# First hand-synchronised version of a fused cross-attention and ternary feed-forward block on five engines

A Trainium2 kernel in raw Bass, reviewed for correctness before it was run.

## The reference

~~~python
import numpy as np
import jax
import jax.numpy as jnp
def _softmax(x, axis=-1):
    return jax.nn.softmax(x, axis=axis)
def _gelu(x):
    return jax.nn.gelu(x, approximate=True)
def _silu(x):
    return jax.nn.silu(x)
def _sigmoid(x):
    return jax.nn.sigmoid(x)
def _layernorm(x, axis=-1, eps=1e-05):
    m = jnp.mean(x, axis=axis, keepdims=True)
    v = jnp.var(x, axis=axis, keepdims=True)
    return (x - m) / jnp.sqrt(v + eps)
def _scatter_add(tgt, idx, src, axis=0):
    return tgt.at[idx].add(src)
def _segment_sum(src, seg, n):
    return jax.ops.segment_sum(src, seg, n)
kernel_name = 'mk_xattn_ffn_d1_seqx_r8_9e84fe'
def setup_inputs(seed: int=0):
    np.random.seed(seed)
    _w = jnp.asarray
    def _rec_inputs():
        import jax
        import jax.numpy as jnp
        _rk = jax.random.key(seed)
        x = -0.0003929 + 0.9999 * jax.random.normal(jax.random.fold_in(_rk, 1), (4, 256, 256), jnp.float32)
        _lenS = 256 - jax.random.randint(jax.random.fold_in(_rk, 7), (4,), 0, max(1, 256 // 4) + 1, jnp.int32)
        _lenS2 = 256 - jax.random.randint(jax.random.fold_in(_rk, 8), (4,), 0, max(1, 256 // 4) + 1, jnp.int32)
        _ctx_1024P = jax.random.normal(jax.random.fold_in(_rk, 11), (4, 16, 128), jnp.float32)
        _ctx_1024c = jax.random.dirichlet(jax.random.fold_in(_rk, 511), 0.3 * jnp.ones((16,), jnp.float32), (4, 256))
        _ctx_1024t = jnp.einsum('bsk,bkd->bsd', _ctx_1024c, _ctx_1024P)
        _ctx_1024t = _ctx_1024t * jax.lax.rsqrt(jnp.mean(jnp.square(_ctx_1024t)) + 1e-12) * 0.953939
        ctx_1024 = 0.000227908 + 0.99994 * (_ctx_1024t + 0.3 * jax.random.normal(jax.random.fold_in(_rk, 611), (4, 256, 128), jnp.float32))
        return (x, ctx_1024)
    x, ctx_1024 = _rec_inputs()
    def _L0_xattn_setup():
        import jax, jax.numpy as jnp
        import numpy as np
        EPS = 1e-05
        def rmsnorm(x, g, eps=EPS):
            var = jnp.mean(jnp.square(x), axis=-1, keepdims=True)
            return x * jax.lax.rsqrt(var + eps) * g
        key = jax.random.key(seed)
        ks = jax.random.split(key, 8)
        B, Sq, Skv = (2, 512, 64)
        dim, cdim, H, D = (256, 128, 16, 128)
        inner = H * D
        s = lambda f: 1.0 / np.sqrt(f)
        return {'hidden_states': jax.random.normal(ks[0], (B, Sq, dim), jnp.float32), 'encoder_hidden_states': jax.random.normal(ks[1], (B, Skv, cdim), jnp.float32), 'Wq': jax.random.normal(ks[2], (dim, inner), jnp.float32) * s(dim), 'Wk': jax.random.normal(ks[3], (cdim, inner), jnp.float32) * s(cdim), 'Wv': jax.random.normal(ks[4], (cdim, inner), jnp.float32) * s(cdim), 'Wo': jax.random.normal(ks[5], (inner, dim), jnp.float32) * s(inner), 'gq': jnp.ones((D,), jnp.float32), 'gk': jnp.ones((D,), jnp.float32)}
    _L0_xattn_all = _L0_xattn_setup()
    _L0_xattn_in = {k: v for k, v in _L0_xattn_all.items() if k in ('Wq', 'Wk', 'Wv', 'Wo', 'gq', 'gk')}
    del _L0_xattn_all
    def _L0_ffn_setup():
        import jax, jax.numpy as jnp
        import numpy as np
        DIM = 256
        HIDDEN = 1024
        GROUP = 64
        def _ternary_weight(w, group_size):
            wb = w.astype(jnp.bfloat16)
            wg = wb.reshape(-1, group_size)
            scale = jnp.clip(jnp.mean(jnp.abs(wg), axis=-1, keepdims=True), 1e-08, None)
            q = jnp.clip(jnp.round(wg / scale), -1.0, 1.0)
            qs = (q * scale).reshape(w.shape).astype(w.dtype)
            return w + jax.lax.stop_gradient(qs - w)
        def _rms_norm(x):
            eps = jnp.asarray(jnp.finfo(x.dtype).eps, x.dtype)
            ms = jnp.mean(jnp.square(x), axis=-1, keepdims=True)
            return x * jax.lax.rsqrt(ms + eps)
        key = jax.random.key(seed)
        k_x, k_fc, k_proj = jax.random.split(key, 3)
        x = jax.random.normal(k_x, (4, 512, DIM), dtype=jnp.float32)
        W_fc = jax.random.normal(k_fc, (HIDDEN, DIM), dtype=jnp.float32) / np.sqrt(DIM)
        W_proj = jax.random.normal(k_proj, (DIM, HIDDEN), dtype=jnp.float32) / np.sqrt(HIDDEN)
        return {'x': x, 'W_fc': W_fc, 'W_proj': W_proj}
    _L0_ffn_all = _L0_ffn_setup()
    _L0_ffn_in = {k: v for k, v in _L0_ffn_all.items() if k in ('W_fc', 'W_proj')}
    del _L0_ffn_all
    return {'x': x, 'ctx_1024': ctx_1024, 'L0_xattn_Wq': _L0_xattn_in['Wq'], 'L0_xattn_Wk': _L0_xattn_in['Wk'], 'L0_xattn_Wv': _L0_xattn_in['Wv'], 'L0_xattn_Wo': _L0_xattn_in['Wo'], 'L0_xattn_gq': _L0_xattn_in['gq'], 'L0_xattn_gk': _L0_xattn_in['gk'], 'L0_ffn_W_fc': _L0_ffn_in['W_fc'], 'L0_ffn_W_proj': _L0_ffn_in['W_proj']}
def reference(x, ctx_1024, L0_xattn_Wq, L0_xattn_Wk, L0_xattn_Wv, L0_xattn_Wo, L0_xattn_gq, L0_xattn_gk, L0_ffn_W_fc, L0_ffn_W_proj):
    import jax
    import jax.numpy as jnp
    def _L0_xattn_ref(hidden_states, encoder_hidden_states, Wq, Wk, Wv, Wo, gq, gk):
        import jax, jax.numpy as jnp
        import numpy as np
        EPS = 1e-05
        def rmsnorm(x, g, eps=EPS):
            var = jnp.mean(jnp.square(x), axis=-1, keepdims=True)
            return x * jax.lax.rsqrt(var + eps) * g
        B, Sq, _ = hidden_states.shape
        Skv = encoder_hidden_states.shape[1]
        D = gq.shape[0]
        H = Wq.shape[1] // D
        scale = 1.0 / np.sqrt(D)
        q = (hidden_states @ Wq).reshape(B, Sq, H, D)
        k = (encoder_hidden_states @ Wk).reshape(B, Skv, H, D)
        v = (encoder_hidden_states @ Wv).reshape(B, Skv, H, D)
        q = rmsnorm(q, gq)
        k = rmsnorm(k, gk)
        scores = jnp.einsum('bqhd,bkhd->bhqk', q, k) * scale
        attn = jax.nn.softmax(scores, axis=-1)
        out = jnp.einsum('bhqk,bkhd->bqhd', attn, v)
        out = out.reshape(B, Sq, H * D)
        return out @ Wo
    def _L0_ffn_ref(x, W_fc, W_proj):
        import jax, jax.numpy as jnp
        import numpy as np
        DIM = 256
        HIDDEN = 1024
        GROUP = 64
        def _ternary_weight(w, group_size):
            wb = w.astype(jnp.bfloat16)
            wg = wb.reshape(-1, group_size)
            scale = jnp.clip(jnp.mean(jnp.abs(wg), axis=-1, keepdims=True), 1e-08, None)
            q = jnp.clip(jnp.round(wg / scale), -1.0, 1.0)
            qs = (q * scale).reshape(w.shape).astype(w.dtype)
            return w + jax.lax.stop_gradient(qs - w)
        def _rms_norm(x):
            eps = jnp.asarray(jnp.finfo(x.dtype).eps, x.dtype)
            ms = jnp.mean(jnp.square(x), axis=-1, keepdims=True)
            return x * jax.lax.rsqrt(ms + eps)
        w1 = _ternary_weight(W_fc, GROUP)
        h = jnp.einsum('bsd,hd->bsh', x, w1)
        h = jnp.square(jax.nn.relu(h))
        hn = _rms_norm(h)
        w2 = _ternary_weight(W_proj, GROUP)
        return jnp.einsum('bsh,dh->bsd', hn, w2)
    x = x + _L0_xattn_ref(_layernorm(x, axis=-1), ctx_1024, L0_xattn_Wq, L0_xattn_Wk, L0_xattn_Wv, L0_xattn_Wo, L0_xattn_gq, L0_xattn_gk)
    x = x + _L0_ffn_ref(_layernorm(x, axis=-1), L0_ffn_W_fc, L0_ffn_W_proj)
    return x
_drawn_inputs = setup_inputs
def setup_inputs(seed=0):
    import zlib
    import numpy as np
    out = dict(_drawn_inputs(seed))
    spreads = {'L0_xattn_gq': (1.0, 0.2), 'L0_xattn_gk': (1.0, 0.2)}
    factors = {}
    for name, (base, spread) in spreads.items():
        noise = np.random.default_rng([zlib.crc32(name.encode()), seed]).standard_normal(out[name].shape)
        drawn = base * np.exp(spread * noise) if base else spread * noise
        out[name] = jnp.asarray(drawn.astype(out[name].dtype))
    for name, factor in factors.items():
        out[name] = (out[name] * factor).astype(out[name].dtype)
    return out
~~~

## The kernel

A first version; none has passed the check yet.

The kernel computes layer norm, 16-head cross-attention with RMS-normalised queries and keys, a residual, a second layer norm and a ternary-weight feed-forward block in one launch. Near-fp32 accuracy comes from splitting operands into high and low f32r parts and issuing three f32r matmuls. Wv and Wo are folded into one matrix per head, and 32 (batch pair, head) steps are software-pipelined with explicit semaphores. The ternary weights are built on VectorE early on. They are transposed after attention, with ScalarE and VectorE sharing the copies out of PSUM.

~~~python
import concourse.bass as bass
from concourse import mybir
from contextlib import ExitStack
def xattn_ffn(nc, x, ctx, Wq, Wk, Wv, Wo, gq, gk, W_fc, W_proj, out):
    f32 = mybir.dt.float32
    f32r = mybir.dt.float32r
    bf16 = mybir.dt.bfloat16
    ALU = mybir.AluOpType
    ACT = mybir.ActivationFunctionType
    AX = mybir.AxisListType
    P = 128
    B, SQ, DIM = x.shape
    SKV, CD = ctx.shape[1:]
    D = gq.shape[0]
    H = Wq.shape[1] // D
    HID = W_fc.shape[0]
    GROUP = 64
    TOK = B * SQ
    NT = TOK // P
    KC = DIM // P
    HT = HID // P
    HALF = TOK // 2
    QT = SQ // P
    KT = SKV // P
    T4 = HALF // P
    STEPS = 2 * H
    NG = KC * HID // GROUP
    EPS = 1e-5
    EPS_F = 2.0 ** -23
    CLIP = 1.00117176771164e-08
    x_v = x.rearrange("b (t p) d -> p (b t) d", p=P)
    ctx_v = ctx.rearrange("b (t p) d -> p (b t) d", p=P)
    out_v = out.rearrange("b (t p) d -> p (b t) d", p=P)
    es = ExitStack()
    with es:
        def sb(name, shape, dt=f32):
            return es.enter_context(nc.sbuf_tensor(name, shape, dt))
        def sem(name):
            return es.enter_context(nc.semaphore(name))
        xt = sb("xt", [P, NT, DIM])
        ct = sb("ct", [P, NT, CD])
        Wr = sb("Wr", [P, H, KC + 1, D])
        Wvr = sb("Wvr", [P, H, D])
        Wor = sb("Wor", [P, H, DIM])
        gqt = sb("gqt", [P, 1])
        gkt = sb("gkt", [P, 1])
        gg = sb("gg", [P, 1])
        fcr = sb("fcr", [P, HT * DIM])
        pjr = sb("pjr", [P, KC * HID])
        ident = sb("ident", [P, P])
        identb = sb("identb", [P, P], bf16)
        ones = sb("ones", [P, 1])
        mhalf = sb("mhalf", [P, NT])
        stats = sb("stats", [P, NT, 6])
        mv = sb("mv", [P, NT, 2])
        lnv = sb("lnv", [P, NT])
        rstd = sb("rstd", [P, NT])
        xn = sb("xn", [P, NT, DIM])
        xTh = sb("xTh", [P, KC, TOK], f32r)
        xTl = sb("xTl", [P, KC, TOK], f32r)
        cTh = sb("cTh", [P, TOK], f32r)
        cTl = sb("cTl", [P, TOK], f32r)
        ch = sb("ch", [P, NT, CD], f32r)
        cl = sb("cl", [P, NT, CD], f32r)
        WvT = xn[:, :, :].rearrange("p t d -> p (t d)").rearrange("p (h c) -> p h c", h=H)
        WWh = sb("WWh", [P, H, DIM], f32r)
        WWl = sb("WWl", [P, H, DIM], f32r)
        wbits = Wvr[:, :, :].rearrange("p h d -> p (h d)").bitcast(bf16)
        wb = wbits[:, 0:NG * GROUP].rearrange("p (n k) -> p n k", k=GROUP)
        neg = wbits[:, NG * GROUP:2 * NG * GROUP].rearrange("p (n k) -> p n k", k=GROUP)
        w1b = sb("w1b", [P, HT, DIM], bf16)
        w2b = sb("w2b", [P, KC, HID], bf16)
        gsum = sb("gsum", [P, NG])
        gsc = sb("gsc", [P, NG], bf16)
        gth = sb("gth", [P, 2, NG])
        w1T = sb("w1T", [P, KC, HID], f32r)
        w2T = sb("w2T", [P, HT, DIM], f32r)
        Wsh = sb("Wsh", [P, KC + 1, D], f32r)
        Wsl = sb("Wsl", [P, KC + 1, D], f32r)
        ksq = sb("ksq", [P, T4, D])
        ssk = sb("ssk", [P, T4])
        kv = sb("kv", [P, T4])
        rk = sb("rk", [P, T4])
        kn = sb("kn", [P, T4, D])
        kh = sb("kh", [P, HALF], f32r)
        kl = sb("kl", [P, HALF], f32r)
        qsq = sb("qsq", [P, HALF])
        qh = sb("qh", [P, HALF], f32r)
        ql = sb("ql", [P, HALF], f32r)
        qv = sb("qv", [P, T4])
        fq = sb("fq", [P, T4])
        mx = [sb(f"mx{b}", [P, QT]) for b in range(2)]
        nb = [sb(f"nb{b}", [P, QT]) for b in range(2)]
        su = [sb(f"su{b}", [P, QT]) for b in range(2)]
        rs = [sb(f"rs{b}", [P, QT]) for b in range(2)]
        Pr = [sb(f"Pr{b}", [P, QT, SKV]) for b in range(2)]
        PTh = sb("PTh", [P, KT, SQ], f32r)
        PTl = sb("PTl", [P, KT, SQ], f32r)
        Oh = [sb(f"Oh{b}", [P, SQ], f32r) for b in range(2)]
        Ol = [sb(f"Ol{b}", [P, SQ], f32r) for b in range(2)]
        flat3 = "p a b -> p (a b)"
        hr = [Pr[0][:, :, :].rearrange(flat3), Pr[1][:, :, :].rearrange(flat3)]
        hs = [kn[:, :, :].rearrange(flat3), ksq[:, :, :].rearrange(flat3)]
        h4 = [qsq, sb("h41", [P, HALF])]
        fv = sb("fv", [P, NT])
        fr = sb("fr", [P, NT])
        yo = xn
        def bank(name):
            return es.enter_context(nc.psum_tensor(name, [P, 512], f32))
        bA = bank("bA")
        bB = bank("bB")
        bS = [bank("bS0"), bank("bS1")]
        bPT = bank("bPT")
        bO = bank("bO")
        bY = [bank("bY0"), bank("bY1")]
        turn_banks = [bS[0], bS[1], bPT, bO, bY[0], bY[1]]
        s_x = sem("s_x"); s_c = sem("s_c"); s_g = sem("s_g"); s_w = [sem(f"s_w{n}") for n in range(2)]
        s_wv = sem("s_wv"); s_wo = sem("s_wo"); s_fc = sem("s_fc"); s_pj = sem("s_pj")
        s_out = sem("s_out")
        s_const0 = sem("s_const0"); s_const = sem("s_const")
        s_mh = sem("s_mh"); s_gg = sem("s_gg")
        s_st = sem("s_st"); s_mv = sem("s_mv"); s_lnv = sem("s_lnv"); s_rstd = sem("s_rstd"); s_xn = sem("s_xn")
        s_turn = sem("s_turn")
        s_th = sem("s_th"); s_tl = sem("s_tl")
        s_ch = sem("s_ch"); s_cl = sem("s_cl")
        s_wvT = sem("s_wvT"); s_wvc = sem("s_wvc")
        s_ww = sem("s_ww"); s_wwh = sem("s_wwh"); s_wwl = sem("s_wwl")
        s_tern = sem("s_tern"); s_wb = sem("s_wb")
        s_wt = sem("s_wt"); s_wtc = sem("s_wtc")
        k_done = sem("k_done"); q_done = sem("q_done"); kt_done = sem("kt_done"); ssq_done = sem("ssq_done")
        s_done = [sem("s_done0"), sem("s_done1")]
        pt_done = sem("pt_done"); av_done = sem("av_done"); y_done = sem("y_done")
        ksq_done = sem("ksq_done"); qsq_done = sem("qsq_done"); qh_done = sem("qh_done")
        pth_done = sem("pth_done"); kh_done = sem("kh_done"); oh_done = sem("oh_done")
        exp_done = [sem("exp_done0"), sem("exp_done1")]
        red_done = sem("red_done"); kv_done = sem("kv_done"); kn_done = sem("kn_done"); ql_done = sem("ql_done")
        ptl_done = sem("ptl_done"); kl_done = sem("kl_done"); ol_done = sem("ol_done"); qv_done = sem("qv_done")
        mx_done = [sem("mx_done0"), sem("mx_done1")]
        nb_done = [sem("nb_done0"), sem("nb_done1")]
        rec_done = [sem("rec_done0"), sem("rec_done1")]
        rk_done = sem("rk_done"); fq_done = sem("fq_done"); ws_hi = sem("ws_hi"); ws_done = sem("ws_done")
        pn_done = [sem("pn_done0"), sem("pn_done1")]
        x1_done = sem("x1_done")
        f1_done = sem("f1_done"); hr_done = sem("hr_done"); hs_done = sem("hs_done")
        sh_done = sem("sh_done"); sl_done = sem("sl_done"); h4_done = sem("h4_done")
        f2_done = sem("f2_done"); fv_done = sem("fv_done"); fr_done = sem("fr_done"); yo_done = sem("yo_done")
        WWsteps = H // 2
        TURNS_LN = KC * TOK // 512
        TURNS_C = TOK // 512
        sTh = WWh[:, :, :].rearrange("p h d -> p (h d)").rearrange("p (j t) -> p j t", j=HT)
        sTl = WWl[:, :, :].rearrange("p h d -> p (h d)").rearrange("p (j t) -> p j t", j=HT)
        h_banks = [bA, bB, bS[0]]
        f_banks = [[bY[0], bY[1]], [bS[1], bPT]]
        block = es.enter_context(nc.Block())
        @block.sync
        def _(sp):
            HH = 4
            sp.dma_start(ct[:, :, :], ctx_v).then_inc(s_c, 16)
            sp.dma_start(xt[:, :, :], x_v).then_inc(s_x, 16)
            for n, (a, b) in enumerate(((0, HH), (HH, H))):
                sp.dma_start(Wr[:, a:b, KC, :], Wk[:, a * D:b * D].rearrange("p (h d) -> p h d", d=D)).then_inc(s_w[n], 16)
                for c in range(KC):
                    sp.dma_start(Wr[:, a:b, c, :],
                                 Wq[c * P:(c + 1) * P, a * D:b * D].rearrange("p (h d) -> p h d", d=D)).then_inc(s_w[n], 16)
                if n == 0:
                    sp.dma_start(Wvr[:, :, :], Wv.rearrange("p (h d) -> p h d", d=D)).then_inc(s_wv, 16)
                    sp.dma_start(Wor[:, :, :], Wo.rearrange("(h p) n -> p h n", p=P)).then_inc(s_wo, 16)
            sp.dma_start(fcr[:, :].rearrange("p (j d) -> p j d", j=HT),
                         W_fc.rearrange("(j p) d -> p j d", p=P)).then_inc(s_fc, 16)
            sp.dma_start(pjr[:, :].rearrange("p (t h) -> p t h", t=KC),
                         W_proj.rearrange("(t p) h -> p t h", p=P)).then_inc(s_pj, 16)
            for n in range(4):
                sp.wait_ge(yo_done, n + 1)
                sp.dma_start(out_v[:, 2 * n:2 * n + 2, :], yo[:, 2 * n:2 * n + 2, :]).then_inc(s_out, 16)
            sp.wait_ge(s_out, 64)
        @block.gpsimd
        def _(gp):
            gp.memset(mhalf[:, :], -0.5).then_inc(s_mh, 1)
            gp.memset(ones[:, :], 1.0).then_inc(s_const, 1)
            gp.memset(ident[:, :], 0.0).then_inc(s_const0, 1)
            gp.memset(identb[:, :], 0.0).then_inc(s_const0, 1)
            gp.wait_ge(s_const0, 2)
            for m in (ident, identb):
                gp.affine_select(out=m[:, :], in_=m[:, :], compare_op=ALU.not_equal, fill=1.0,
                                 base=0, pattern=[[-1, P]], channel_multiplier=1).then_inc(s_const, 1)
            gp.wait_ge(s_mh, 1)
            def split_w(n, h):
                if not isinstance(n, int) or n >= 1:
                    gp.wait_ge(q_done, n)
                gp.tensor_copy(Wsh[:, :, :], Wr[:, h, :, :]).then_inc(ws_hi, 1)
                gp.wait_ge(ws_hi, n + 1)
                gp.wait_ge(s_mh, 1)
                gp.tensor_tensor(Wsl[:, :, :], Wr[:, h, :, :], Wsh[:, :, :].bitcast(f32),
                                 ALU.subtract).then_inc(ws_done, 1)
            def norm(n, b):
                gp.wait_ge(rec_done[b], n + 1)
                gp.wait_ge(s_mh, 1)
                for t in range(QT):
                    last = gp.tensor_scalar(Pr[b][:, t, :], Pr[b][:, t, :], rs[b][:, t:t + 1], 1.0,
                                            ALU.mult, ALU.mult)
                last.then_inc(pn_done[b], 1)
            def rsqrt_k(n):
                gp.wait_ge(kv_done, n + 1)
                gp.tensor_tensor(rk[:, :], kv[:, :], mhalf[:, 0:T4], ALU.pow).then_inc(rk_done, 1)
            def rsqrt_q(n):
                gp.wait_ge(qv_done, n + 1)
                gp.tensor_tensor(fq[:, :], qv[:, :], mhalf[:, 0:T4], ALU.pow).then_inc(fq_done, 1)
            gp.wait_ge(s_w[0], 48)
            split_w(0, 0)
            gp.wait_ge(s_lnv, 1)
            gp.tensor_tensor(rstd[:, :], lnv[:, :], mhalf[:, :], ALU.pow).then_inc(s_rstd, 1)
            rsqrt_k(0)
            split_w(1, 1)
            rsqrt_q(0)
            norm(0, 0)
            gp.wait_ge(s_w[1], 48)
            def body(i, h2, ahead=True, split=True):
                if ahead:
                    rsqrt_k(i + 1)
                norm(i, 1)
                if split:
                    split_w(i + 2, h2)
                if ahead:
                    rsqrt_q(i + 1)
                    norm(i + 1, 0)
            with gp.Fori(0, H - 2) as i:
                body(i, i + 2)
            body(H - 2, 0)
            body(H - 1, 1)
            with gp.Fori(H, STEPS - 2) as i:
                body(i, i + 2 - H)
            body(STEPS - 2, 0, split=False)
            body(STEPS - 1, 0, ahead=False, split=False)
            for g in range(2):
                gp.wait_ge(s_lnv, 2 + g)
                gp.tensor_tensor(rstd[:, g * T4:(g + 1) * T4], lnv[:, g * T4:(g + 1) * T4], mhalf[:, 0:T4],
                                 ALU.pow).then_inc(s_rstd, 1)
            for g in range(2):
                for j in range(HT):
                    m = g * HT + j
                    gp.wait_ge(hs_done, m + 1)
                    if m >= 2:
                        gp.wait_ge(f2_done, m - 1)
                    gp.tensor_tensor(h4[m % 2][:, :], hs[m % 2][:, :], hs[m % 2][:, :], ALU.mult).then_inc(h4_done, 1)
                gp.wait_ge(fv_done, g + 1)
                gp.tensor_tensor(fr[:, g * T4:(g + 1) * T4], fv[:, g * T4:(g + 1) * T4], mhalf[:, 0:T4],
                                 ALU.pow).then_inc(fr_done, 1)
        @block.scalar
        def _(act):
            act.dma_start(gqt[:, :], gq.rearrange("(p o) -> p o", o=1)).then_inc(s_g, 16)
            act.dma_start(gkt[:, :], gk.rearrange("(p o) -> p o", o=1)).then_inc(s_g, 16)
            act.wait_ge(s_c, 16)
            act.activation(ch[:, :, :], ct[:, :, :], ACT.Copy).then_inc(s_ch, 1)
            for n in range(TURNS_C + TURNS_LN):
                act.wait_ge(s_turn, n + 1)
                if n < TURNS_C:
                    dst = cTh[:, n * 512:(n + 1) * 512]
                else:
                    c, g = divmod(n - TURNS_C, 2)
                    dst = xTh[:, c, g * 512:(g + 1) * 512]
                act.activation(dst, turn_banks[n][:, :], ACT.Copy).then_inc(s_th, 1)
            def sq_k(n):
                act.wait_ge(k_done, n + 1)
                if not isinstance(n, int) or n >= 1:
                    act.wait_ge(kv_done, n)
                act.activation(ksq[:, :, :].rearrange("p t d -> p (t d)"), bB[:, :], ACT.Square).then_inc(ksq_done, 1)
            def q_parts(n):
                act.wait_ge(q_done, n + 1)
                act.activation(qsq[:, :], bA[:, :], ACT.Square).then_inc(qsq_done, 1)
                act.activation(qh[:, :], bA[:, :], ACT.Copy).then_inc(qh_done, 1)
            def pt_hi(i, b):
                act.wait_ge(pt_done, 2 * i + b + 1)
                act.activation(PTh[:, :, :].rearrange("p k q -> p (k q)"), bPT[:, :], ACT.Copy).then_inc(pth_done, 1)
            def k_hi(n):
                act.wait_ge(kt_done, n + 1)
                act.activation(kh[:, :], bB[:, :], ACT.Copy, scale=gg[:, 0:1]).then_inc(kh_done, 1)
            def o_hi(i, b):
                act.wait_ge(av_done, 2 * i + b + 1)
                act.activation(Oh[b][:, :], bO[:, b * SQ:(b + 1) * SQ], ACT.Copy).then_inc(oh_done, 1)
            def exps(n, b):
                act.wait_ge(nb_done[b], n + 1)
                for t in range(QT):
                    last = act.activation(Pr[b][:, t, :], bS[b][:, t * SKV:(t + 1) * SKV], ACT.Exp,
                                          bias=nb[b][:, t:t + 1], scale=fq[:, QT * b + t:QT * b + t + 1],
                                          accum_out=su[b][:, t:t + 1])
                last.then_inc(exp_done[b], 1)
            sq_k(0)
            q_parts(0)
            for n in range(H // 4):
                act.wait_ge(s_wvT, n + 1)
                act.activation(WvT[:, 4 * n:4 * n + 4, :].rearrange("p h c -> p (h c)"),
                               turn_banks[n][:, :], ACT.Copy).then_inc(s_wvc, 1)
            for n in range(WWsteps):
                act.wait_ge(s_ww, n + 1)
                act.activation(WWh[:, 2 * n:2 * n + 2, :].rearrange("p h d -> p (h d)"),
                               turn_banks[2 + n % 4][:, :], ACT.Copy).then_inc(s_wwh, 1)
            act.wait_ge(s_gg, 1)
            k_hi(0)
            exps(0, 0)
            exps(0, 1)
            def body(i, ahead=True):
                if ahead:
                    sq_k(i + 1)
                    q_parts(i + 1)
                pt_hi(i, 0)
                if ahead:
                    k_hi(i + 1)
                o_hi(i, 0)
                pt_hi(i, 1)
                if ahead:
                    exps(i + 1, 0)
                o_hi(i, 1)
                if ahead:
                    exps(i + 1, 1)
            with act.Fori(0, STEPS - 1) as i:
                body(i)
            body(STEPS - 1, ahead=False)
            for n in range(8):
                act.wait_ge(s_wt, n + 1)
                if n % 2 == 0:
                    if n < 4:
                        dst = w1T[:, n // 2, (n % 2) * 512:(n % 2 + 1) * 512]
                    else:
                        dst = w2T[:, 2 * (n - 4):2 * (n - 4) + 2, :].rearrange("p j d -> p (j d)")
                    act.activation(dst, turn_banks[n % 4][:, :].bitcast(bf16)[:, 0:512], ACT.Copy).then_inc(s_wtc, 1)
            for n in range(TURNS_LN):
                act.wait_ge(s_turn, TURNS_C + TURNS_LN + n + 1)
                g, c = divmod(n, 2)
                act.activation(xTh[:, c, g * 512:(g + 1) * 512], turn_banks[n][:, :], ACT.Copy).then_inc(s_th, 1)
            for m in range(2 * HT):
                act.wait_ge(f1_done, m + 1)
                act.activation(hr[m % 2][:, :], h_banks[m % 3][:, :], ACT.Relu).then_inc(hr_done, 1)
                act.wait_ge(hr_done, m + 1)
                if m >= 2:
                    act.wait_ge(sl_done, m - 1)
                    act.wait_ge(h4_done, m - 1)
                act.activation(hs[m % 2][:, :], hr[m % 2][:, :], ACT.Square).then_inc(hs_done, 1)
        @block.tensor
        def _(pe):
            def three(dst, sth, stl, mvh, mvl, start, stop, **kw):
                pe.matmul(dst, sth, mvh, start=start, stop=False, **kw)
                pe.matmul(dst, sth, mvl, start=False, stop=False, **kw)
                return pe.matmul(dst, stl, mvh, start=False, stop=stop, **kw)
            pe.wait_ge(s_const, 3)
            pe.wait_ge(s_c, 16)
            for n in range(TURNS_C):
                for t in range(4):
                    last = pe.transpose(turn_banks[n][:, t * P:(t + 1) * P], ct[:, 4 * n + t, :], ident[:, :])
                last.then_inc(s_turn, 1)
            pe.wait_ge(s_xn, 1)
            for n in range(TURNS_LN):
                c, g = divmod(n, 2)
                for t in range(4):
                    last = pe.transpose(turn_banks[TURNS_C + n][:, t * P:(t + 1) * P],
                                        xn[:, 4 * g + t, c * P:(c + 1) * P], ident[:, :])
                last.then_inc(s_turn, 1)
            def keys(n, g):
                pe.wait_ge(ws_done, n + 1)
                if not isinstance(n, int) or n >= 1:
                    pe.wait_ge(kl_done, n)
                for t in range(T4):
                    s = slice(g * HALF + t * P, g * HALF + (t + 1) * P)
                    last = three(bB[:, t * D:(t + 1) * D], cTh[:, s], cTl[:, s], Wsh[:, KC, :], Wsl[:, KC, :], True, True)
                last.then_inc(k_done, 1)
            def queries(n, g):
                if not isinstance(n, int) or n >= 1:
                    pe.wait_ge(qv_done, n)
                s = slice(g * HALF, (g + 1) * HALF)
                for c in range(KC):
                    last = three(bA[:, :], Wsh[:, c, :], Wsl[:, c, :], xTh[:, c, s], xTl[:, c, s], c == 0, c == KC - 1)
                last.then_inc(q_done, 1)
            def turn_p(i, b):
                pe.wait_ge(pn_done[b], i + 1)
                if not isinstance(i, int) or i + b >= 1:
                    pe.wait_ge(ptl_done, 2 * i + b)
                for t in range(QT):
                    for k in range(KT):
                        last = pe.transpose(bPT[:, k * SQ + t * P:k * SQ + (t + 1) * P],
                                            Pr[b][:, t, k * P:(k + 1) * P], ident[:, :])
                last.then_inc(pt_done, 1)
            def turn_k(n):
                pe.wait_ge(kn_done, n + 1)
                for t in range(T4):
                    last = pe.transpose(bB[:, t * P:(t + 1) * P], kn[:, t, :], ident[:, :])
                last.then_inc(kt_done, 1)
            def project(i, b, h, start):
                pe.wait_ge(ol_done, 2 * i + b + 1)
                for t in range(QT):
                    s = slice(t * P, (t + 1) * P)
                    last = three(bY[b][:, t * DIM:(t + 1) * DIM], Oh[b][:, s], Ol[b][:, s],
                                 WWh[:, h, :], WWl[:, h, :], start and t == 0, False, skip_group_check=True)
                last.then_inc(y_done, 1)
            def attend(i, b, g):
                pe.wait_ge(ptl_done, 2 * i + b + 1)
                for k in range(KT):
                    t = (2 * g + b) * KT + k
                    last = three(bO[:, b * SQ:(b + 1) * SQ], ch[:, t, :], cl[:, t, :],
                                 PTh[:, k, :], PTl[:, k, :], k == 0, k == KT - 1)
                last.then_inc(av_done, 1)
            def sums_q(n):
                pe.wait_ge(qsq_done, n + 1)
                pe.wait_ge(ql_done, n + 1)
                for t in range(T4):
                    last = pe.matmul(bA[:, t:t + 1], qsq[:, t * P:(t + 1) * P], ones[:, :], start=True, stop=True)
                last.then_inc(ssq_done, 1)
            def scores(n, b):
                pe.wait_ge(kl_done, n + 1)
                if not isinstance(n, int) or n >= 1:
                    pe.wait_ge(exp_done[b], n)
                m = slice(b * SKV, (b + 1) * SKV)
                for t in range(QT):
                    s = slice(b * SQ + t * P, b * SQ + (t + 1) * P)
                    last = three(bS[b][:, t * SKV:(t + 1) * SKV], qh[:, s], ql[:, s], kh[:, m], kl[:, m], True, True)
                last.then_inc(s_done[b], 1)
            pe.wait_ge(s_tl, TURNS_C)
            keys(0, 0)
            pe.wait_ge(s_tl, TURNS_C + TURNS_LN)
            queries(0, 0)
            pe.wait_ge(s_wv, 16)
            for n in range(H // 4):
                for t in range(4):
                    last = pe.transpose(turn_banks[n][:, t * P:(t + 1) * P], Wvr[:, 4 * n + t, :], ident[:, :])
                last.then_inc(s_wvT, 1)
            pe.wait_ge(s_wo, 16)
            for n in range(WWsteps):
                pe.wait_ge(s_wvc, n // 2 + 1 if n >= 4 else 4)
                if n >= 4:
                    pe.wait_ge(s_wwl, n - 3)
                for t in range(2):
                    last = pe.matmul(turn_banks[2 + n % 4][:, t * DIM:(t + 1) * DIM], WvT[:, 2 * n + t, :],
                                     Wor[:, 2 * n + t, :], start=True, stop=True)
                last.then_inc(s_ww, 1)
            turn_k(0)
            sums_q(0)
            scores(0, 0)
            scores(0, 1)
            pe.wait_ge(s_wwl, WWsteps)
            pe.wait_ge(s_cl, 1)
            def body(i, g, gn, h, hp, first=False, second=False, ahead=True, before=True):
                if ahead:
                    keys(i + 1, gn)
                    queries(i + 1, gn)
                turn_p(i, 0)
                if before:
                    project(i - 1, 1, hp, second)
                if ahead:
                    turn_k(i + 1)
                attend(i, 0, g)
                turn_p(i, 1)
                if ahead:
                    sums_q(i + 1)
                    scores(i + 1, 0)
                attend(i, 1, g)
                if first and g == 1:
                    pe.wait_ge(x1_done, 1)
                project(i, 0, h, first)
                if ahead:
                    scores(i + 1, 1)
            for g in range(2):
                f = g * H
                body(f, g, g, 0, H - 1, first=True, before=g == 1)
                if g == 1:
                    pe.wait_ge(x1_done, 2)
                body(f + 1, g, g, 1, 0, second=True)
                with pe.Fori(f + 2, f + H - 1) as i:
                    body(i, g, g, i - f, i - f - 1)
                body(f + H - 1, g, 1, H - 1, H - 2, ahead=g == 0)
            project(STEPS - 1, 1, H - 1, False)
            pe.wait_ge(s_tern, 10)
            for n in range(8):
                if n >= 4:
                    pe.wait_ge(s_wtc, n - 3)
                dst = turn_banks[n % 4][:, :].bitcast(bf16)
                for t in range(4):
                    if n < 4:
                        src = w1b[:, (n % 2) * 4 + t, (n // 2) * P:(n // 2 + 1) * P]
                    else:
                        j, c = 2 * (n - 4) + t // 2, t % 2
                        src = w2b[:, c, j * P:(j + 1) * P]
                    last = pe.transpose(dst[:, t * P:(t + 1) * P], src, identb[:, :])
                last.then_inc(s_wt, 1)
            pe.wait_ge(s_wtc, 8)
            for n in range(TURNS_LN):
                g, c = divmod(n, 2)
                pe.wait_ge(s_xn, 2 + g)
                for t in range(4):
                    last = pe.transpose(turn_banks[n][:, t * P:(t + 1) * P],
                                        xn[:, 4 * g + t, c * P:(c + 1) * P], ident[:, :])
                last.then_inc(s_turn, 1)
            def up(m):
                g, j = divmod(m, HT)
                if j == 0:
                    pe.wait_ge(s_tl, TURNS_C + TURNS_LN + 2 * (g + 1) if m else TURNS_C + 2 * TURNS_LN)
                if m >= 3:
                    pe.wait_ge(hr_done, m - 2)
                s = slice(g * HALF, (g + 1) * HALF)
                for c in range(KC):
                    w = w1T[:, c, j * P:(j + 1) * P]
                    pe.matmul(h_banks[m % 3][:, :], w, xTh[:, c, s], start=c == 0, stop=False)
                    last = pe.matmul(h_banks[m % 3][:, :], w, xTl[:, c, s], start=False, stop=c == KC - 1)
                last.then_inc(f1_done, 1)
            def down(m):
                g, j = divmod(m, HT)
                pe.wait_ge(sl_done, m + 1)
                for t in range(T4):
                    dst = f_banks[g][t // 2][:, (t % 2) * DIM:(t % 2 + 1) * DIM]
                    s = slice(t * P, (t + 1) * P)
                    for part in (sTh, sTl):
                        pe.matmul(dst, part[:, j, s], w2T[:, j, :], start=j == 0 and t % 2 == 0 and part is sTh,
                                  stop=False, skip_group_check=True)
                pe.wait_ge(h4_done, m + 1)
                for t in range(T4):
                    col = g * T4 + t
                    last = pe.matmul(bO[:, col:col + 1], h4[m % 2][:, t * P:(t + 1) * P], ones[:, :],
                                     start=j == 0 and t == 0, stop=False, skip_group_check=True)
                last.then_inc(f2_done, 1)
            up(0)
            up(1)
            for m in range(2 * HT):
                if m + 2 < 2 * HT:
                    up(m + 2)
                down(m)
        @block.vector
        def _(dve):
            dve.wait_ge(s_g, 32)
            dve.tensor_tensor(gg[:, :], gqt[:, :], gkt[:, :], ALU.mult).then_inc(s_gg, 1)
            def layernorm(tiles, call):
                a, b = tiles
                for t in range(a, b):
                    last = dve.bn_stats(stats[:, t, :], xt[:, t, :])
                last.then_inc(s_st, 1)
                dve.wait_ge(s_st, call)
                for t in range(a, b):
                    last = dve.bn_aggr(mv[:, t, :], stats[:, t, :])
                last.then_inc(s_mv, 1)
                dve.wait_ge(s_mv, call)
                dve.tensor_scalar(lnv[:, a:b], mv[:, a:b, 1], EPS, None, ALU.add).then_inc(s_lnv, 1)
                dve.wait_ge(s_rstd, call)
                for t in range(a, b):
                    last = dve.tensor_scalar(xn[:, t, :], xt[:, t, :], mv[:, t, 0:1], rstd[:, t:t + 1],
                                             ALU.subtract, ALU.mult)
                last.then_inc(s_xn, 1)
            def low(dst, src, hi):
                return dve.tensor_tensor(dst, src, hi.bitcast(f32), ALU.subtract)
            dve.wait_ge(s_x, 16)
            layernorm((0, NT), 1)
            dve.wait_ge(s_ch, 1)
            low(cl[:, :, :], ct[:, :, :], ch[:, :, :]).then_inc(s_cl, 1)
            for n in range(TURNS_C + TURNS_LN):
                dve.wait_ge(s_th, n + 1)
                if n < TURNS_C:
                    s = slice(n * 512, (n + 1) * 512)
                    low(cTl[:, s], turn_banks[n][:, :], cTh[:, s]).then_inc(s_tl, 1)
                else:
                    c, g = divmod(n - TURNS_C, 2)
                    s = slice(g * 512, (g + 1) * 512)
                    low(xTl[:, c, s], turn_banks[n][:, :], xTh[:, c, s]).then_inc(s_tl, 1)
            def var_k(n):
                dve.wait_ge(ksq_done, n + 1)
                dve.tensor_reduce(ssk[:, :], ksq[:, :, :], AX.X, ALU.add).then_inc(red_done, 1)
                dve.wait_ge(red_done, n + 1)
                dve.tensor_scalar(kv[:, :], ssk[:, :], 1.0 / D, EPS, ALU.mult, ALU.add).then_inc(kv_done, 1)
            def norm_k(n):
                dve.wait_ge(rk_done, n + 1)
                dve.tensor_tensor(kn[:, :, :], bB[:, :].rearrange("p (t d) -> p t d", t=T4),
                                  rk[:, :].unsqueeze(2).broadcast_to([P, T4, D]), ALU.mult).then_inc(kn_done, 1)
            def q_lo(n):
                dve.wait_ge(qh_done, n + 1)
                low(ql[:, :], bA[:, :], qh[:, :]).then_inc(ql_done, 1)
            def pt_lo(i, b):
                dve.wait_ge(pth_done, 2 * i + b + 1)
                low(PTl[:, :, :].rearrange("p k q -> p (k q)"), bPT[:, :],
                    PTh[:, :, :].rearrange("p k q -> p (k q)")).then_inc(ptl_done, 1)
            def k_lo(n):
                dve.wait_ge(kh_done, n + 1)
                dve.scalar_tensor_tensor(kl[:, :], bB[:, :], gg[:, 0:1], kh[:, :].bitcast(f32),
                                         ALU.mult, ALU.subtract).then_inc(kl_done, 1)
            def o_lo(i, b):
                dve.wait_ge(oh_done, 2 * i + b + 1)
                low(Ol[b][:, :], bO[:, b * SQ:(b + 1) * SQ], Oh[b][:, :]).then_inc(ol_done, 1)
            def var_q(n):
                dve.wait_ge(ssq_done, n + 1)
                dve.tensor_scalar(qv[:, :], bA[:, 0:T4], EPS * D, None, ALU.add).then_inc(qv_done, 1)
            def maxes(n, b):
                dve.wait_ge(s_done[b], n + 1)
                dve.tensor_reduce(mx[b][:, :], bS[b][:, :].rearrange("p (t k) -> p t k", t=QT), AX.X,
                                  ALU.max).then_inc(mx_done[b], 1)
                dve.wait_ge(mx_done[b], n + 1)
                dve.wait_ge(fq_done, n + 1)
                dve.scalar_tensor_tensor(nb[b][:, :], mx[b][:, :], -1.0, fq[:, QT * b:QT * (b + 1)],
                                         ALU.mult, ALU.mult).then_inc(nb_done[b], 1)
            def recip(n, b):
                dve.wait_ge(exp_done[b], n + 1)
                dve.reciprocal(rs[b][:, :], su[b][:, :]).then_inc(rec_done[b], 1)
            var_k(0)
            norm_k(0)
            q_lo(0)
            for n in range(WWsteps):
                dve.wait_ge(s_wwh, n + 1)
                s = slice(2 * n, 2 * n + 2)
                low(WWl[:, s, :].rearrange("p h d -> p (h d)"), turn_banks[2 + n % 4][:, :],
                    WWh[:, s, :].rearrange("p h d -> p (h d)")).then_inc(s_wwl, 1)
            k_lo(0)
            var_q(0)
            maxes(0, 0)
            maxes(0, 1)
            recip(0, 0)
            for n, (raw, loaded, dst) in enumerate(((fcr, s_fc, w1b), (pjr, s_pj, w2b))):
                t0 = 5 * n
                dve.wait_ge(loaded, 16)
                if n:
                    dve.wait_ge(s_tern, t0)
                if n == 0:
                    dve.wait_ge(s_wvT, H // 4)
                dve.tensor_copy(wbits[:, 0:NG * GROUP], raw[:, :]).then_inc(s_wb, 1)
                dve.wait_ge(s_wb, 2 * n + 1)
                dve.tensor_reduce(gsum[:, :], wb[:, :, :], AX.X, ALU.add,
                                  apply_absolute_value=True).then_inc(s_tern, 1)
                dve.wait_ge(s_tern, t0 + 1)
                dve.tensor_scalar(gsc[:, :], gsum[:, :], 1.0 / GROUP, CLIP, ALU.mult, ALU.max).then_inc(s_tern, 1)
                dve.wait_ge(s_tern, t0 + 2)
                dve.tensor_scalar(gth[:, 0, :], gsc[:, :], 257.0 / 512.0, None, ALU.mult)
                dve.tensor_scalar(gth[:, 1, :], gsc[:, :], -257.0 / 512.0, None, ALU.mult).then_inc(s_tern, 1)
                dve.wait_ge(s_tern, t0 + 3)
                shape = [P, NG, GROUP]
                flat = dst[:, :, :].rearrange("p a b -> p (a b)").rearrange("p (n k) -> p n k", k=GROUP)
                dve.tensor_tensor(flat, wb[:, :, :], gth[:, 0, :].unsqueeze(2).broadcast_to(shape), ALU.is_gt)
                dve.tensor_tensor(neg[:, :, :], wb[:, :, :], gth[:, 1, :].unsqueeze(2).broadcast_to(shape),
                                  ALU.is_lt).then_inc(s_tern, 1)
                dve.wait_ge(s_tern, t0 + 4)
                dve.tensor_tensor(flat, flat, neg[:, :, :], ALU.subtract).then_inc(s_wb, 1)
                dve.wait_ge(s_wb, 2 * n + 2)
                dve.tensor_tensor(flat, flat, gsc[:, :].unsqueeze(2).broadcast_to(shape),
                                  ALU.mult).then_inc(s_tern, 1)
            def body(i, ahead=True, evac=None):
                if ahead:
                    var_k(i + 1)
                recip(i, 1)
                if ahead:
                    norm_k(i + 1)
                    q_lo(i + 1)
                pt_lo(i, 0)
                if ahead:
                    k_lo(i + 1)
                o_lo(i, 0)
                pt_lo(i, 1)
                if ahead:
                    var_q(i + 1)
                    maxes(i + 1, 0)
                o_lo(i, 1)
                if ahead:
                    maxes(i + 1, 1)
                    recip(i + 1, 0)
            def residual(g, b):
                dve.wait_ge(y_done, 2 * (g * H + H - 1) + b + 1)
                t = T4 * g + QT * b
                dst = xt[:, t:t + QT, :].rearrange("p t d -> p (t d)")
                dve.tensor_tensor(dst, bY[b][:, :], dst, ALU.add).then_inc(x1_done, 1)
            with dve.Fori(0, H - 1) as i:
                body(i)
            body(H - 1)
            residual(0, 0)
            var_k(H + 1)
            recip(H, 1)
            norm_k(H + 1)
            q_lo(H + 1)
            residual(0, 1)
            pt_lo(H, 0)
            k_lo(H + 1)
            o_lo(H, 0)
            pt_lo(H, 1)
            var_q(H + 1)
            maxes(H + 1, 0)
            o_lo(H, 1)
            maxes(H + 1, 1)
            recip(H + 1, 0)
            with dve.Fori(H + 1, STEPS - 1) as i:
                body(i)
            body(STEPS - 1, ahead=False)
            residual(1, 0)
            residual(1, 1)
            for n in range(8):
                dve.wait_ge(s_wt, n + 1)
                dve.wait_ge(s_wtc, n)
                if n % 2 == 1:
                    if n < 4:
                        dst = w1T[:, n // 2, (n % 2) * 512:(n % 2 + 1) * 512]
                    else:
                        dst = w2T[:, 2 * (n - 4):2 * (n - 4) + 2, :].rearrange("p j d -> p (j d)")
                    dve.tensor_copy(dst, turn_banks[n % 4][:, :].bitcast(bf16)[:, 0:512]).then_inc(s_wtc, 1)
            dve.wait_ge(x1_done, 4)
            for g in range(2):
                layernorm((g * T4, (g + 1) * T4), 2 + g)
            for n in range(TURNS_LN):
                dve.wait_ge(s_th, TURNS_C + TURNS_LN + n + 1)
                g, c = divmod(n, 2)
                s = slice(g * 512, (g + 1) * 512)
                low(xTl[:, c, s], turn_banks[n][:, :], xTh[:, c, s]).then_inc(s_tl, 1)
            def finish(g):
                dve.wait_ge(f2_done, HT * (g + 1))
                dve.tensor_scalar(fv[:, g * T4:(g + 1) * T4], bO[:, g * T4:(g + 1) * T4], 1.0 / HID, EPS_F,
                                  ALU.mult, ALU.add).then_inc(fv_done, 1)
                dve.wait_ge(fr_done, g + 1)
                for t in range(T4):
                    src = f_banks[g][t // 2][:, (t % 2) * DIM:(t % 2 + 1) * DIM]
                    n = g * T4 + t
                    last = dve.scalar_tensor_tensor(yo[:, n, :], src, fr[:, n:n + 1], xt[:, n, :], ALU.mult, ALU.add)
                    if t % 2:
                        last.then_inc(yo_done, 1)
            for m in range(2 * HT):
                g, j = divmod(m, HT)
                dve.wait_ge(hs_done, m + 1)
                if g == 1:
                    dve.wait_ge(f2_done, j + 1)
                dve.tensor_copy(sTh[:, j, :], hs[m % 2][:, :]).then_inc(sh_done, 1)
                dve.wait_ge(sh_done, m + 1)
                low(sTl[:, j, :], hs[m % 2][:, :], sTh[:, j, :]).then_inc(sl_done, 1)
                if m == HT:
                    finish(0)
            finish(1)
_INS = ['x', 'ctx_1024', 'L0_xattn_Wq', 'L0_xattn_Wk', 'L0_xattn_Wv', 'L0_xattn_Wo', 'L0_xattn_gq', 'L0_xattn_gk',
        'L0_ffn_W_fc', 'L0_ffn_W_proj']
def kernel(**inputs):
    import numpy as np
    import concourse.bacc as bacc
    from concourse import mybir
    from concourse.bass_utils import run_bass_kernel_spmd
    nc = bacc.Bacc("TRN2", target_bir_lowering=False, num_devices=1)
    arrays, args = {}, []
    for name in _INS:
        a = np.ascontiguousarray(inputs[name])
        arrays[f"in_{name}"] = a
        args.append(nc.dram_tensor(f"in_{name}", a.shape, mybir.dt.from_np(a.dtype), kind="ExternalInput").ap())
    args.append(nc.dram_tensor("out", arrays["in_x"].shape, mybir.dt.float32, kind="ExternalOutput").ap())
    xattn_ffn(nc, *args)
    r = run_bass_kernel_spmd(nc, [arrays], core_ids=[0])
    return r.results[0]["out"]
~~~

## The check

The check is the build for the chip, then a run in the instruction-level simulator with its race detector on. The run must end, and the outputs must be finite and agree with the reference within bounds. The ways it can end:

A. it passes
B. a data race: two accesses to the same memory (SBUF, PSUM or DRAM) that nothing orders, a PSUM bank conflict among them
C. a semaphore race: a wait that different increments can meet, or an increment or clear that is not ordered with a wait and can change what the wait sees
D. deadlock or hang: instructions wait on each other for ever, whether the build finds the cycle, the simulator stops, or the run times out
E. NaN or inf turns up in an output or on the way
F. wrong values: finite, but they differ from the reference by more than the check allows
G. a read of memory that was never written or still holds another tile's data, or an access out of bounds
H. the build refuses the kernel: no space, an operand or instruction that the hardware rules do not allow, or a check of the builder such as low-precision accumulation
I. the chip stops the program with an error

## The review, before the run

**Space and shapes.** The large SBUF tensors total 208,640 bytes per partition and the small ones about 1.4 KB, below the about 212,800 usable. The eight PSUM tensors are one bank each. About 80 semaphores are used. `wbits` holds 4096 bf16 values, exactly `wb` plus `neg`.

**Attention loop, checked safe.**
- `bA`: Square, Copy, `q_lo`, `sums_q`, `var_q` and the next `queries` are chained by `qh_done`, `ql_done`, `ssq_done` and `qv_done`.
- `bB`: `keys` waits for `kl_done`. `turn_k` waits for `kn_done`, which follows the Square through `ksq_done`, `kv_done` and `rk_done`.
- `bO` halves share a bank. `attend(i, 1)` waits for `ptl_done >= 2i+2`, which VectorE raises after `o_lo(i, 0)`.
- `PTh`: `pt_hi(i, 1)` follows `o_hi(i, 0)`, which waited for `av_done`.
- `Pr`, `su`, `rs`, `fq`: each rewrite follows the last reader through `pt_done`, `nb_done` or `rec_done`.
- `Wsh`: `split_w(n)` waits for `q_done >= n`. Heads run 0..15 twice.
- `bY`: the second half's start flags wait for `x1_done` 1 and 2. `y_done` 31 and 32 match `project(15, 0)` and `project(15, 1)`.
- Walking body(0) and body(16) on all engines finds no cycle.

**Same-engine dependencies.** `s_st`, `s_mv`, `red_done`, `mx_done`, `s_tern`, `s_wb`, `ws_hi` and `hr_done` are among the semaphores that cover them. VectorE reads `gg` after `kh_done`, which ScalarE raises after waiting for `s_gg`.

**Feed-forward, checked safe.** `finish(0)` reads `bO` while `down(8)` will write other columns of that bank. `down(8)` waits for `h4_done >= 9`, and GpSimd reaches that only after `fv_done`, so the two are ordered. `sTh` reuse waits for `f2_done`. `yo_done` counts to 4.

**Numerics.** The 257/512 threshold reproduces bf16 round-half-even at 0.5. `EPS * D` folds in the 1/sqrt(D) scale. The pow bases are positive.

**Least trusted: `s_wtc` in the weight transposes.** It is the only semaphore that two compute engines increment: ScalarE for even n, VectorE for odd n. TensorE reuses four banks behind the count `pe.wait_ge(s_wtc, n - 3)`, so it needs increment number k to come from copy k-1.

VectorE keeps its side in turn with `dve.wait_ge(s_wtc, n)`. ScalarE waits only for `act.wait_ge(s_wt, n + 1)` and never looks at `s_wtc`. TensorE issues n = 0..3 with no bank wait, so `s_wt` reaches 4 early.

After copy 0, copy 1 (VectorE, bank `bS[1]`) and copy 2 (ScalarE, bank `bPT`) are both free to run, with nothing between them. Count 2 can therefore mean {0, 1} or {0, 2}.

- TensorE at n = 5 waits for `s_wtc >= 2` and then overwrites `turn_banks[1]`. Under {0, 2}, VectorE may still be reading that bank.
- At n = 7 the count 4 can be {0, 1, 2, 4}, so `turn_banks[3]` may still be unread by copy 3.
- n = 4 is safe because copy 1 waits for count 1. n = 6 is safe because every way to reach 3 contains copy 2.

Timing does not rescue it. From the Trainium skill's "VectorE: DVE Perf Modes" cycle table, a 512-element PSUM copy is about (172+512)/1.2 = 570 ns on ScalarE and (120+512)/0.96 = 658 ns on VectorE. Copy 2 can also start straight behind copy 0, while copy 1 must first see copy 0's increment. The wrong order is at least as likely as the right one. The final `pe.wait_ge(s_wtc, 8)` is sound.

A detector that checks which increments can satisfy a wait reports this on the semaphore. One that follows only memory would report the TensorE write against VectorE's read of `bS[1]`. Everything earlier in the program appears ordered, so this should be the first report. A builder limit, such as GpSimd `ALU.pow` or Copy with a tensor scale, is the main other risk.

Chances: A 0.09, B 0.16, C 0.62, D 0.02, E 0.01, F 0.02, G 0.01, H 0.06, I 0.01

Forecast: C

## The result

The version failed with a semaphore race.

~~~text
SemaphoreRace: DVE (I-2041) waits for semaphore $132 s_wtc >= 2, which can be met by Activation (I-393) (incremented it to 2) and also by Activation (I-393) (incremented it to 2), Activation (I-396) (incremented it to 4): on hardware the wait may pass after either.
~~~

## The repair

A later version passed the same check. Against the failing version:

~~~diff
--- before.py
+++ after.py
@@ -118,7 +118,7 @@
         s_wv = sem("s_wv"); s_wo = sem("s_wo"); s_fc = sem("s_fc"); s_pj = sem("s_pj")
         s_out = sem("s_out")
         s_const0 = sem("s_const0"); s_const = sem("s_const")
-        s_mh = sem("s_mh"); s_gg = sem("s_gg")
+        s_own = sem("s_own"); s_mh = sem("s_mh"); s_gg = sem("s_gg")
         s_st = sem("s_st"); s_mv = sem("s_mv"); s_lnv = sem("s_lnv"); s_rstd = sem("s_rstd"); s_xn = sem("s_xn")
         s_turn = sem("s_turn")
         s_th = sem("s_th"); s_tl = sem("s_tl")
@@ -126,7 +126,7 @@
         s_wvT = sem("s_wvT"); s_wvc = sem("s_wvc")
         s_ww = sem("s_ww"); s_wwh = sem("s_wwh"); s_wwl = sem("s_wwl")
         s_tern = sem("s_tern"); s_wb = sem("s_wb")
-        s_wt = sem("s_wt"); s_wtc = sem("s_wtc")
+        s_wt = sem("s_wt"); s_wtc = [sem("s_wtc0"), sem("s_wtc1")]
         k_done = sem("k_done"); q_done = sem("q_done"); kt_done = sem("kt_done"); ssq_done = sem("ssq_done")
         s_done = [sem("s_done0"), sem("s_done1")]
         pt_done = sem("pt_done"); av_done = sem("av_done"); y_done = sem("y_done")
@@ -189,12 +189,12 @@
                     gp.wait_ge(q_done, n)
                 gp.tensor_copy(Wsh[:, :, :], Wr[:, h, :, :]).then_inc(ws_hi, 1)
                 gp.wait_ge(ws_hi, n + 1)
-                gp.wait_ge(s_mh, 1)
+                gp.sem_inc(s_own, 1)
                 gp.tensor_tensor(Wsl[:, :, :], Wr[:, h, :, :], Wsh[:, :, :].bitcast(f32),
                                  ALU.subtract).then_inc(ws_done, 1)
             def norm(n, b):
                 gp.wait_ge(rec_done[b], n + 1)
-                gp.wait_ge(s_mh, 1)
+                gp.sem_inc(s_own, 1)
                 for t in range(QT):
                     last = gp.tensor_scalar(Pr[b][:, t, :], Pr[b][:, t, :], rs[b][:, t:t + 1], 1.0,
                                             ALU.mult, ALU.mult)
@@ -322,7 +322,7 @@
                         dst = w1T[:, n // 2, (n % 2) * 512:(n % 2 + 1) * 512]
                     else:
                         dst = w2T[:, 2 * (n - 4):2 * (n - 4) + 2, :].rearrange("p j d -> p (j d)")
-                    act.activation(dst, turn_banks[n % 4][:, :].bitcast(bf16)[:, 0:512], ACT.Copy).then_inc(s_wtc, 1)
+                    act.activation(dst, turn_banks[n % 4][:, :].bitcast(bf16)[:, 0:512], ACT.Copy).then_inc(s_wtc[0], 1)
             for n in range(TURNS_LN):
                 act.wait_ge(s_turn, TURNS_C + TURNS_LN + n + 1)
                 g, c = divmod(n, 2)
@@ -469,7 +469,7 @@
             pe.wait_ge(s_tern, 10)
             for n in range(8):
                 if n >= 4:
-                    pe.wait_ge(s_wtc, n - 3)
+                    pe.wait_ge(s_wtc[n % 2], (n - 4) // 2 + 1)
                 dst = turn_banks[n % 4][:, :].bitcast(bf16)
                 for t in range(4):
                     if n < 4:
@@ -479,7 +479,8 @@
                         src = w2b[:, c, j * P:(j + 1) * P]
                     last = pe.transpose(dst[:, t * P:(t + 1) * P], src, identb[:, :])
                 last.then_inc(s_wt, 1)
-            pe.wait_ge(s_wtc, 8)
+            for q in s_wtc:
+                pe.wait_ge(q, 4)
             for n in range(TURNS_LN):
                 g, c = divmod(n, 2)
                 pe.wait_ge(s_xn, 2 + g)
@@ -681,13 +682,12 @@
             residual(1, 1)
             for n in range(8):
                 dve.wait_ge(s_wt, n + 1)
-                dve.wait_ge(s_wtc, n)
                 if n % 2 == 1:
                     if n < 4:
                         dst = w1T[:, n // 2, (n % 2) * 512:(n % 2 + 1) * 512]
                     else:
                         dst = w2T[:, 2 * (n - 4):2 * (n - 4) + 2, :].rearrange("p j d -> p (j d)")
-                    dve.tensor_copy(dst, turn_banks[n % 4][:, :].bitcast(bf16)[:, 0:512]).then_inc(s_wtc, 1)
+                    dve.tensor_copy(dst, turn_banks[n % 4][:, :].bitcast(bf16)[:, 0:512]).then_inc(s_wtc[1], 1)
             dve.wait_ge(x1_done, 4)
             for g in range(2):
                 layernorm((g * T4, (g + 1) * T4), 2 + g)
~~~

## Which parts matter

Each of these was run through the same check:

- only the part of the repair at lines 121 to 121 (from `s_mh = sem("s_mh"); s_gg = sem("s_gg")`) of the failing version: failed with a semaphore race, as before
- the repair without its part at lines 197 to 197 (from `gp.wait_ge(s_mh, 1)`) of the failing version: passed the check

## Why

**The fault.** `s_wtc` counts the eight copies that take transposed weights out of PSUM, and two engines raise it. ScalarE raises it after copies 0, 2, 4 and 6; VectorE raises it after copies 1, 3, 5 and 7. Every wait on it below the full count of 8 is written as if increment k came from copy k-1. Nothing makes ScalarE keep that order, because its loop waits only with `act.wait_ge(s_wt, n + 1)`. TensorE issues n = 0 to 3 with no bank wait, so `s_wt` reaches 4 without any copy.

**The message.** The waiter is VectorE with value 2. The only VectorE wait on this semaphore is `dve.wait_ge(s_wtc, n)`, and value 2 is its trip n = 2. In code order it stands after VectorE's copy 1 in trip n = 1.

Count 1 must be ScalarE's copy 0, since copy 1 itself waits for count 1. The message says that an Activation instruction (I-393) raised the count to 2. ScalarE's second increment is copy 2, so in this run copy 2 finished before copy 1. The intended meaning of count 2 was copies 0 and 1; here it was copies 0 and 2.

The second set in the message adds another ScalarE increment, I-396, which took the count to 4. ScalarE can thus go on raising the count without regard to this wait. The wait has no single set of increments that meets it, because VectorE's copy 1 and ScalarE's copy 2 are unordered: count 2 can be {0, 1} or {0, 2}.

**Where the same miscount matters for data.** VectorE's wait guards little: copy n needs only `s_wt`, and the destination slices are disjoint. TensorE's `pe.wait_ge(s_wtc, n - 3)` guards the reuse of the banks. At n = 5 it asks for count 2, which copies 0 and 2 can supply while VectorE still reads `turn_banks[1]`. At n = 7 it asks for count 4, which copies 0, 1, 2 and 4 can supply with `turn_banks[3]` unread.

**What the repair does.**
- `s_wtc` becomes a pair. ScalarE raises only `s_wtc[0]` and VectorE only `s_wtc[1]`, so each count grows in one engine's own order.
- TensorE waits with `pe.wait_ge(s_wtc[n % 2], (n - 4) // 2 + 1)`. That asks for copy 0 at n = 4, copy 1 at n = 5, copy 2 at n = 6 and copy 3 at n = 7. Each is the last reader of the bank about to be overwritten.
- The closing wait asks for 4 on each, which is all eight copies.
- `dve.wait_ge(s_wtc, n)` is deleted, and no data depended on it.

This is a cure. The bank reuse is now tied to the right copy, and ScalarE and VectorE still work in parallel.

**What has nothing to do with it.** Declaring `s_own` alone left the same failure. The repair passed without the replacement of `gp.wait_ge(s_mh, 1)` in `norm`, so this check does not need that line. The like replacement in `split_w` is on GpSimd and touches no `s_wtc`; no run leaves it out alone.

**Not settled.** The `s_wtc` parts alone were not run. Deleting only the VectorE wait was not run; by the count above TensorE's waits would stay ambiguous. The message does not say whether I-396 is copy 4 or copy 6, nor why the VectorE wait was reported before TensorE's. Whether TensorE's write overlapped VectorE's read in this run is not shown.

## On a chip

Yes, it could do harm: the VectorE wait that was reported is harmless in itself, but the same count lets TensorE write `turn_banks[1]` or `turn_banks[3]` while VectorE still reads it. The Trainium skill's "PSUM — Partial Sum Buffer" says that a TensorE write and a VectorE read on one bank and quadrant at once raise an error notification and that the colliding read returns wrong data, and a write that lands before the copy would give wrong weights with no error. This rests on that page and the code; no chip run is shown.

## The review in hindsight

The forecast was right. The deciding step was to look for a semaphore that two compute engines increment, find `s_wtc`, and see that ScalarE "waits only for `act.wait_ge(s_wt, n + 1)` and never looks at `s_wtc`". Writing out that count 2 can be {0, 1} or {0, 2} gave the exact event that the tool later named.

There is one omission. The review says "VectorE keeps its side in turn with `dve.wait_ge(s_wtc, n)`", which is true of the copies: each VectorE copy does follow the ScalarE copy before it. It also rightly places the harm at TensorE's n = 5 and n = 7, but it does not ask which increments can meet the VectorE wait. The tool reported the VectorE wait itself, at value 2. Applying the same two sets to every wait on the semaphore would have shown that this one is ambiguous too. The TensorE analysis still holds, because that is where the data is at risk.

## What to carry to other kernels

When two engines share out a list of copies, give each engine its own completion semaphore; a joint count says how many copies are done, not which. For every intermediate wait on a shared count, list each set of increments that can reach the value, and require that all of them contain the copy being waited for. The detector may still report a wait that several such sets can meet: the one it named here protected no data. A wait for the full total does not have this ambiguity, since only the whole set reaches it. One engine waiting its turn does not order the other.
